# A change to a kernel

A Trainium2 kernel in raw Bass. Each change is traced through the code before it is run; then its result is given, and at the end why.

## The inputs

From the reference program:

~~~python
kernel_name = 'mk_decoder_preln_d2_seqx_r8_81a32a'
~~~

The reference program's inputs, by name, type and shape:

~~~text
x: float32 [4, 512, 128]
ctx_1024: float32 [4, 77, 128]
L0_attn_wq: float32 [128, 1024]
L0_attn_wk: float32 [128, 1024]
L0_attn_wv: float32 [128, 1024]
L0_attn_wo: float32 [1024, 128]
L0_attn_proj: float32 [64, 64]
L0_attn_w1: float32 [128, 512]
L0_attn_b1: float32 [512]
L0_attn_w2: float32 [512, 128]
L0_attn_b2: float32 [128]
L0_attn_g1: float32 [128]
L0_attn_beta1: float32 [128]
L0_attn_g2: float32 [128]
L0_attn_beta2: float32 [128]
L0_xattn_Wq: float32 [128, 128]
L0_xattn_bq: float32 [128]
L0_xattn_Wk: float32 [128, 128]
L0_xattn_bk: float32 [128]
L0_xattn_Wv: float32 [128, 128]
L0_xattn_bv: float32 [128]
L0_ffn_W1: float32 [8, 128, 512]
L0_ffn_b1: float32 [8, 512]
L0_ffn_W2: float32 [8, 512, 128]
L0_ffn_b2: float32 [8, 128]
L0_ffn_Wg: float32 [128, 8]
L0_ffn_bg: float32 [8]
L1_attn_W_in: float32 [128, 512]
L1_attn_conv_w: float32 [256, 1, 4]
L1_attn_conv_b: float32 [256]
L1_attn_W_xproj: float32 [256, 33]
L1_attn_A_log: float32 [256, 16]
L1_attn_D: float32 [256]
L1_attn_W_out: float32 [256, 128]
L1_xattn_Wq: float32 [128, 128]
L1_xattn_Wk: float32 [128, 128]
L1_xattn_Wv: float32 [128, 128]
L1_ffn_Wg: float32 [128, 24]
L1_ffn_W1: float32 [24, 128, 512]
L1_ffn_b1: float32 [24, 512]
L1_ffn_W2: float32 [24, 512, 128]
L1_ffn_b2: float32 [24, 128]
L1_ffn_ln_hid_w: float32 [4, 512]
L1_ffn_ln_hid_b: float32 [4, 512]
L1_ffn_ln_out_w: float32 [128]
L1_ffn_ln_out_b: float32 [128]
~~~

## The kernel

This version passes the check below. Parts that the changes do not touch are left out, as marked.

~~~python
from contextlib import ExitStack
import concourse.bass as bass
# ... lines 3 to 8 stand in the diff
AX = mybir.AxisListType
P = 128
def decoder(nc, a, out, stop=None):
    B, S, D = a["x"].shape
# ... lines 13 to 15 left out
    FF = a["L0_attn_w1"].shape[1]
    FC = FF // P
    SK = a["ctx_1024"].shape[1]
    E0 = a["L0_ffn_W1"].shape[0]
    DI = a["L1_attn_conv_w"].shape[0]
    IC = DI // P
    KC = a["L1_attn_conv_w"].shape[2]
    NS = a["L1_attn_A_log"].shape[1]
    NX = 2 * NS + 1
    E1 = a["L1_ffn_W1"].shape[0]
# ... lines 26 to 29 left out
    with ExitStack() as ctx:
        def sb(name, shape, dt=F32, at=ctx):
            return at.enter_context(nc.sbuf_tensor(name, shape, dt))
        def sem(name):
            return ctx.enter_context(nc.semaphore(name))
        bank = [ctx.enter_context(nc.psum_tensor(f"bank{i}", [P, 512], F32)) for i in range(8)]
        x_all = sb("x_all", [P, B * T, D])
        u_all = sb("u_all", [P, B * T, D])
        ident = sb("ident", [P, P])
        NROWS = 78
        rows = sb("rows", [NROWS, P])
        cols = sb("cols", [P, NROWS])
        tick = sb("tick", [P, 2])
# ... lines 43 to 49 stand in the diff
        def s1(name, shape, dt=F32):
            return sb(name, shape, dt, ph)
        def two(name, shape, dt=F32):
# ... lines 53 to 65 left out
        win = s1("win", [P, 2 * DI])
# ... lines 67 to 87 left out
        hT = two("hT", [P, S])
# ... lines 89 to 116 left out
        xpad = two("xpad", [P, IC, S + KC - 1])
# ... lines 118 to 123 left out
        def part(flat, n, at, rows=P):
# ... lines 125 to 134 left out
        cv = [eb, big[:, 0:2]]
        xc = [rb, big[:, 2:4]]
        sz = [qT, big[:, 4:6]]
# ... lines 138 to 146 left out
        names = ("var_ready rstd_ready ln_ready lnT_done hT_ready v_done v_act v_dve qk_done phi_parts phi_ready "
                 "kt_done ktm_ready state_done state_ready scores_done st_ready apply_done attn_evac atT_done atT_evac "
                 "y_done ff_done ff_ready sc_done sd_ready p_ready pT_done pT_ready lg_done comb_ready combT_done "
                 "combT_ready up_done up_act up_dve acc_done xz_done xp_ready cv_ready xc_ready sz_ready ssm_done ct_done "
                 "xcT_done xcT_ready ct_ready ssm_ready abs_ready u_ready w_ready l_ready db_ready hm_done hm_ready yt_done "
# ... lines 152 to 158 stand in the diff
         y_done, ff_done, ff_ready, sc_done, sd_ready, p_ready, pT_done, pT_ready, lg_done, comb_ready, combT_done,
         combT_ready, up_done, up_act, up_dve, acc_done, xz_done, xp_ready, cv_ready, xc_ready, sz_ready, ssm_done,
         ct_done, xcT_done, xcT_ready, ct_ready, ssm_ready, abs_ready, u_ready, w_ready, l_ready, db_ready, hm_done,
         hm_ready, yt_done, yt_ready, xs_ready, xa_ready, x_free, md_ready, me_ready, x_kept, neg_ready) = [s[n] for n in names]
        VEC_PRE, VEC_STEPS = 2, 190
        N_LN, N_LN_ALL, N_POW, N_Y = 6, 7, 8, 14
# ... lines 165 to 171 stand in the diff
        @block.sync
        def _(sp):
            n = [0]
            def load(dst, src):
                sp.dma_start(dst, src).then_inc(w_in, 16)
# ... lines 177 to 266 left out
        def _(pe):
            mm, tr = nc.tensor.matmul, nc.tensor.transpose
# ... lines 269 to 302 left out
            with pe.Fori(0, B // 2) as pr:
                ps_q, ps_k, ps_s, ps_o, ps_x, ps_t = bank[0], bank[1], bank[2:4], bank[4:6], bank[6], bank[7]
                four, y_bank = (*ps_s, *ps_o), (ps_q, ps_k)
# ... lines 306 to 443 left out
                def experts(q):
# ... lines 445 to 453 left out
                    l.then_inc(combT_done, 1)
                    up(0)
                    pe.wait_ge(combT_ready, pr * 2 + q + 1)
                    if q:
                        pe.wait_ge(acc_done, pr * (2 * E0) + E0)
# ... lines 459 to 461 left out
                    for e in range(E0):
                        if e + 1 < E0:
                            up(e + 1)
                        pe.wait_ge(up_act, at(pr, EXPERTS + q, 2 * 2 * E0, q * 2 * E0 + 2 * e + 2))
                        pe.wait_ge(up_dve, at(pr, EXPERTS + q, 2 * 2 * E0, q * 2 * E0 + 2 * e + 2))
                        if e:
                            pe.wait_ge(acc_done, at(pr, EXPERTS + q, 2 * E0, q * E0 + e))
                        down(q, (ps_k, ps_q)[e % 2], big[:, 4 * (e % 2):4 * (e % 2) + 4, :], e0w2[:, e], FC)
# ... lines 470 to 481 stand in the diff
                                   start=(c == 0), stop=(c == IC - 1))
                    l.then_inc(ssm_done[q], 1)
                    if q:
                        pe.wait_ge(xcT_ready[0], pr * IC + IC)
# ... lines 486 to 493 left out
                def ssm_mean(q):
                    pe.wait_ge(db_ready[q], pr + 1)
                    pe.wait_ge(xcT_ready[q], at(pr, q, IC, IC))
                    for t in range(T):
                        l = mm(ps_s[q][0:NS, 0:DI], dB[q][:, t, :], xcT[q][:, t, :, :], start=(t == 0), stop=(t == T - 1))
                    l.then_inc(hm_done[q], 1)
# ... lines 500 to 506 stand in the diff
                        mm(ps_o[c][:], hmT[q][:, c * P:(c + 1) * P], cT[q][:], start=True, stop=True).then_inc(yt_done[q], 1)
                def ssm_down(q):
                    pe.wait_ge(yt_ready[q], at(pr, q, IC, IC))
                    down(q, y_bank[q], yT[q], wout, IC)
# ... lines 511 to 541 left out
        def _(act):
# ... lines 543 to 570 left out
            with act.Fori(0, B // 2) as pr:
                ps_q, ps_k, ps_s, ps_o, ps_x, ps_t = bank[0], bank[1], bank[2:4], bank[4:6], bank[6], bank[7]
                four, y_bank = (*ps_s, *ps_o), (ps_q, ps_k)
# ... lines 574 to 622 left out
                def cross_probs(q, i):
                    act.wait_ge(pT_done[q], at(pr, q, 2, i + 1))
                    af(pT[q][:], ps_t[0:SK, :], ACT.Copy).then_inc(pT_ready[q], 1)
# ... lines 626 to 630 left out
                def experts(q):
                    act.wait_ge(combT_done, pr * 2 + q + 1)
                    af(combT[q][:], ps_t[0:E0, :], ACT.Copy).then_inc(combT_ready, 1)
                    for e in range(E0):
                        for c in (0, 2):
                            act.wait_ge(up_done, at(pr, EXPERTS + q, 2 * FC * E0, q * FC * E0 + FC * e + c + 1))
# ... lines 637 to 639 left out
                            af(big[:, 4 * (e % 2) + c, :], four[(c + 2) % 4][:], ACT.Relu, bias=cols[:, r:r + 1])\
                                .then_inc(up_act, 1)
# ... lines 642 to 656 stand in the diff
                        af(xcT[q][:, :, 2 * c:2 * c + 2, :], (ps_t, ps_q)[c][:].rearrange("p (t h d) -> p t h d", t=T, d=DH),
                           ACT.Copy).then_inc(xcT_ready[q], 1)
                    act.wait_ge(ct_done[q], pr + 1)
                    af(cT[q][:], ps_k[0:NS, :], ACT.Copy).then_inc(ct_ready[q], 1)
# ... lines 661 to 665 left out
                def ssm_out(q):
                    act.wait_ge(hm_done[q], pr + 1)
                    af(hmT[q][:], ps_s[q][0:NS, 0:DI], ACT.Copy).then_inc(hm_ready[q], 1)
                def keep(q):
                    act.wait_ge(ln_ready[q], at(pr, q, N_LN_ALL, N_LN_ALL))
                    af(x_all[:, bass.ds(pr * (2 * T) + q * T, T), :], xr[q][:], ACT.Copy)
                    af(u_all[:, bass.ds(pr * (2 * T) + q * T, T), :], xh[q][:], ACT.Copy).then_inc(x_kept[q], 1)
# ... lines 673 to 707 left out
        def _(dve):
# ... lines 709 to 716 left out
            with dve.Fori(0, B // 2) as pr:
                ps_q, ps_k, ps_s, ps_o, ps_x, ps_t = bank[0], bank[1], bank[2:4], bank[4:6], bank[6], bank[7]
                four, y_bank = (*ps_s, *ps_o), (ps_q, ps_k)
                def link(ins):
                    n[0] += 1
                    ins.then_inc(vec, 1)
                    dve.wait_ge(vec, pr * VEC_STEPS + VEC_PRE + n[0])
# ... lines 724 to 727 left out
                def moments(q, src, eps=1e-5):
                    for t in range(T):
                        l = v.bn_stats(st[q][:, t, :], src[:, t, :])
                    link(l)
                    v.tensor_copy(tick[:, 0:1], half[:, 0:1])
                    for t in range(T):
                        l = v.bn_aggr(mv[q][:, t, :], st[q][:, t, :])
                    link(l)
                    v.tensor_scalar(ve[q][:], mv[q][:, :, 1], eps, None, ALU.add).then_inc(var_ready[q], 1)
# ... lines 737 to 846 left out
                def experts(q):
                    def hidden(e):
                        for c in (1, 3):
                            dve.wait_ge(up_done, at(pr, EXPERTS + q, 2 * FC * E0, q * FC * E0 + FC * e + c + 1))
# ... lines 851 to 853 left out
                            v.tensor_scalar(big[:, 4 * (e % 2) + c, :], four[(c + 2) % 4][:], cols[:, r:r + 1], 0.0,
                                            ALU.add, ALU.max).then_inc(up_dve, 1)
# ... lines 856 to 858 left out
                    for e in range(E0):
# ... lines 860 to 865 left out
                        l.then_inc(acc_done, 1)
                        dve.wait_ge(acc_done, at(pr, EXPERTS + q, 2 * E0, q * E0 + e + 1))
                    moments(q, xr[q])
# ... lines 869 to 875 stand in the diff
                        for k in range(KC - 1):
                            l = v.scalar_tensor_tensor(cv[q][:, c, :], xpad[q][:, c, k:k + S], convw[:, c, k:k + 1],
# ... lines 878 to 884 stand in the diff
                    x0, neg, u, w, ln, d, z, dl = ssm[q][:, :, 0], *(sp_x[q][:, i, :] for i in (0, 2, 3, 4, 5, 6, 7))
# ... lines 886 to 952 left out
        NG = T
        NT = B * T
        TG = B
        CAP = -(-2 * (B * S // NG) // E1)
        CS = CAP + CAP % 2
        RS = P // 2
        NK = E1 // 2
        EQ = 8
        NQ = E1 // EQ
        WS = E1 * CS
        NF = 7
        assert CS <= RS and EQ * CS <= 512 and NG % 2 == 0
        hd = sb("hd", [P, 2 * NK * FF])
        disp = sb("disp", [P, 2, TG, E1 * RS])
# ... lines 967 to 973 stand in the diff
        b224 = sb("b224", [E1, D])
        lnw = sb("lnw", [P, D])
        lnb = sb("lnb", [P, D])
# ... lines 977 to 980 left out
        slp = sb("slp", [P, TG, 2, 2])
# ... lines 982 to 989 left out
        gate = sb("gate", [P, 2, NK])
# ... lines 991 to 993 left out
        mv6 = sb("mv6", [P, TG, 2])
        ve6 = sb("ve6", [P, TG])
        rs6 = sb("rs6", [P, TG])
        ob = sb("ob", [P, 2, TG, D])
# ... lines 998 to 1004 stand in the diff
        h0 = NT * P + 6 * TW
        i24 = hd[:, h0:h0 + TW].rearrange("p (t e) -> p t e", e=E1)
        i24i = hd[:, h0 + TW:h0 + 2 * TW].bitcast(I32).rearrange("p (t e) -> p t e", e=E1)
        eci = hd[:, h0 + 2 * TW:h0 + 2 * TW + NK].bitcast(I32)
        h1 = h0 + 3 * TW + WS
        oh1b, oh2b = (hd[:, h1 + i * TW:h1 + i * TW + TW // 2].bitcast(BF16).rearrange("p (t e) -> p t e", e=E1)
                      for i in range(2))
        iwi = hd[:, h0 + 3 * TW:h0 + 3 * TW + WS].bitcast(I32)
        def slots(gi, b):
# ... lines 1014 to 1023 stand in the diff
        U_D2 = U_UP + E1
        U_DOWN = U_D2 + 2 * FC * NQ
        U_ALL = U_DOWN + E1 // 4
        VEC2_PRE, VEC2_STEPS = 46, 47
        N_C1 = 2 * TG + 2
        assert U_UP % 2 == 0 and U_D2 % 2 == 0 and U_DOWN % 2 == 0 and U_ALL % 2 == 0
        bg = lambda x: x.rearrange("p (b g) d -> p b g d", g=NG)
        block2 = ctx.enter_context(nc.Block())
        @block2.sync
        def _(sp):
            for dst, src in ((b124[:], a["L1_ffn_b1"]), (b224[:], a["L1_ffn_b2"]), (wg24[:], a["L1_ffn_Wg"]),
                             (lnw[:], a["L1_ffn_ln_out_w"].rearrange("(o d) -> o d", o=1).to_broadcast([P, D])),
                             (lnb[:], a["L1_ffn_ln_out_b"].rearrange("(o d) -> o d", o=1).to_broadcast([P, D]))):
                sp.dma_start(dst, src).then_inc(w2_in, 16)
# ... lines 1038 to 1040 left out
            def load(kind, e, k):
                if kind == 0:
                    src, dst = w_dram[0][:, bass.ds(e, 1), :], ring[:, k:k + 1, :]
                else:
                    src = w_dram[1][:, bass.ds(e, 1), :, :].rearrange("p e c d -> p (e c) d")
                    dst = ring[:, k, :].rearrange("p (c d) -> p c d", c=FC)
                sp.dma_start(dst, src).then_inc(slot_in[k], 16)
            for pair in range(NP2):
                for kind in range(2):
                    used, base = ((pA, pair * U_DOWN + U_UP), (w_used, pair * E1))[kind]
                    if pair or kind:
                        before, last = ((w_used, pair * E1), (pA, pair * U_DOWN + U_UP + E1))[kind]
                        for k in range(NR):
                            sp.wait_ge(before, last - NR + k + 1)
                            load(kind, k, k)
                    with sp.Fori(1, NC) as c:
                        for k in range(NR):
                            sp.wait_ge(used, c * NR + (base - NR + k + 1))
                            load(kind, c * NR + k, k)
        @block2.gpsimd
        def _(pool):
            g_ = nc.gpsimd
            g_.iota(iwi, pattern=[[1, WS]], base=0, channel_multiplier=0)
            g_.iota(eci[0:RS], pattern=[[2, NK]], base=0, channel_multiplier=0).then_inc(k2, 1)
            pool.wait_ge(k2, 1)
            g_.iota(eci[RS:P], pattern=[[2, NK]], base=1, channel_multiplier=0).then_inc(k2, 1)
            pool.wait_ge(k2, 2)
            g_.iota(i24i, pattern=[[0, NT], [1, E1]], base=0, channel_multiplier=0)
            g_.memset(one[:], 1.0)
            g_.memset(tri[:], 1.0).then_inc(k2, 1)
# ... lines 1071 to 1088 stand in the diff
        @block2.tensor
        def _(pe):
            mm, tr = nc.tensor.matmul, nc.tensor.transpose
# ... lines 1092 to 1113 left out
            pe.wait_ge(r2_ready, 1)
            with pe.Fori(0, NP2) as pg:
                def bank_a(u):
                    if u >= 4:
                        pe.wait_ge((evA_act, evA_dve)[u % 2], pg * (U_ALL // 2) + (u - 4) // 2 + 1)
                    return bank[u % 4]
                pe.wait_ge(pair_act, pg + 1)
                pe.wait_ge(pair_dve, pg + 1)
                for gi in range(2):
                    for b in range(TG):
                        l = tr(bank[4 + gi][0:E1, b * P:(b + 1) * P], combp[:, b, gi, :], ident[:])
                    l.then_inc(cT_done, 1)
                for gi in range(2):
                    pe.wait_ge(disp_ready, pg * 2 + gi + 1)
# ... lines 1128 to 1135 stand in the diff
                        for b in range(TG):
                            hot = disp[:, gi, b, :].bitcast(BF16).rearrange("p (s h) -> p s h", h=2)[:, :, 1]
# ... lines 1138 to 1186 stand in the diff
                pe.wait_ge(pads_ready, pg + 1)
                for e in range(E1):
                    if e % 4 == 0:
                        ps = bank_a(U_DOWN + e // 4)
                    pe.wait_ge(slot_in[e % NR], (pg * (2 * E1 // NR) + (E1 // NR + e // NR + 1)) * 16)
                    for c in range(FC):
# ... lines 1193 to 1210 stand in the diff
            for i in (0, 2):
                act.wait_ge(uT_done, i + 1)
                af(uT[:, i * 512:(i + 1) * 512], bank[i][:], ACT.Copy).then_inc(uT_act, 1)
# ... lines 1214 to 1216 left out
            with act.Fori(0, NP2) as pg:
                two = bass.ds(pg * 2, 2)
                def taken(u):
# ... lines 1220 to 1246 stand in the diff
                    r = gi * FC + c
# ... lines 1248 to 1253 stand in the diff
                    for gi in range(2):
                        for par in range(2):
# ... lines 1256 to 1265 stand in the diff
                        .rearrange("p b g d -> p (b g) d")
                    act.dma_start(dst, ob[:, gi, :, :]).then_inc(out_done, 16)
                act.wait_ge(out_done, pg * 32 + 32)
        @block2.vector
        def _(dve):
            v = nc.vector
            n = [0]
            def link0(ins):
                n[0] += 1
                ins.then_inc(vec2, 1)
                dve.wait_ge(vec2, n[0])
# ... lines 1277 to 1332 left out
            v.tensor_copy(t1, t2).then_inc(r2_ready, 1)
            dve.wait_ge(r2_ready, 1)
            assert n[0] == VEC2_PRE, n
            n[0] = 0
            with dve.Fori(0, NP2) as pg:
                two = bass.ds(pg * 2, 2)
                def link(ins):
                    n[0] += 1
                    ins.then_inc(vec2, 1)
                    dve.wait_ge(vec2, pg * VEC2_STEPS + VEC2_PRE + n[0])
                def taken(u):
                    dve.wait_ge(pA, pg * U_DOWN + u + 1)
# ... lines 1345 to 1350 stand in the diff
                              .rearrange("p g c -> p (g c)"))
                v.tensor_copy(lbp[:], cols[:, R_LB:R_LB + NG * FC].rearrange("p (g c) -> p g c", c=FC)[:, two, :]
# ... lines 1353 to 1364 stand in the diff
                v.tensor_copy(cT24[:, 1, :], bank[5][0:E1, :]).then_inc(cT_dve, 1)
                for m in range(1, 2 * NQ, 2):
                    gi, q = m // NQ, m % NQ
                    v.tensor_copy(xT[:, q * EQ:(q + 1) * EQ, gi, 0:CS],
                                  taken(U_DISP + m)[:, 0:EQ * CS].rearrange("p (e s) -> p e s", s=CS))\
                        .then_inc(evA_dve, 1)
# ... lines 1371 to 1381 left out
                link(v.tensor_tensor(gs[:], gs[:], gt[:], ALU.subtract))
                v.tensor_tensor(gate[:], gate[:], gs[:], ALU.add).then_inc(gate_ready, 1)
                for e in range(1, E1, 2):
# ... lines 1385 to 1399 stand in the diff
                    link(l)
                    v.tensor_copy(tick[:, 0:1], half[:, 0:1])
                    for b in range(len(src)):
                        l = v.bn_aggr(mv6[:, b, :], st6[:, b, :])
                    link(l)
# ... lines 1405 to 1419 stand in the diff
                    o = d2T[:, c, q * EQ:(q + 1) * EQ, gi, 0:CS]
# ... lines 1421 to 1427 stand in the diff
                        for par in range(2):
# ... lines 1429 to 1439 stand in the diff
                        l = v.tensor_scalar(zb[:, b, :], zb[:, b, :], mv6[:, b, 0:1], rs6[:, b:b + 1],
                                            ALU.subtract, ALU.mult)
# ... lines 1442 to 1444 left out
                    v.tensor_tensor(ob[:, gi, :, :], zb, bg(x_all[:])[:, :, bass.ds(pg * 2 + gi, 1), :]
                                    .rearrange("p b g d -> p (b g) d"), ALU.add).then_inc(o_ready, 1)
# ... lines 1447 to 1463 left out
~~~

## The check

Each version is built for the chip and then run in the instruction-level simulator with its race detector on. The run must end, and the outputs must be finite and agree with the reference within bounds. A version can fail by a data race, a semaphore race, a deadlock, NaN or inf, wrong values, a read of memory that it has not written, or a refusal by the build. The simulator fills memory that was never written with NaN and refuses most reads of bytes that still belong to an earlier tile.

## Change 1, to the kernel above

~~~diff
--- before.py
+++ after.py
@@ -3,6 +3,7 @@
 from concourse import mybir
 F32 = mybir.dt.float32
 BF16 = mybir.dt.bfloat16
+F32R = mybir.dt.float32r
 I32 = mybir.dt.int32
 ALU = mybir.AluOpType
 ACT = mybir.ActivationFunctionType
@@ -43,7 +44,7 @@
         half = sb("half", [P, T])
         R_AB1, R_EB1, R_G1, R_BE1, R_G2, R_BE2, R_BQ, R_BK, R_CB, R_DS, R_LW, R_LB = (
             0, 4, 36, 37, 38, 39, 40, 41, 42, 44, 46, 62)
-        NR = 8
+        NR = 6
         ring = sb("ring", [P, NR, FF])
         slot_in = [sem(f"slot_in{k}") for k in range(NR)]
         ph = ctx.enter_context(ExitStack())
@@ -152,7 +153,7 @@
                  "yt_ready xs_ready xa_ready x_free md_ready me_ready x_kept neg_ready").split()
         in_turn = ("v_done v_act v_dve qk_done phi_parts phi_ready neg_ready kt_done ktm_ready state_done "
                            "state_ready scores_done st_ready apply_done attn_evac atT_done atT_evac ff_done ff_ready up_done "
-                           "up_act up_dve acc_done combT_done combT_ready").split()
+                           "up_act up_dve acc_done combT_done combT_ready xz_done xp_ready sz_ready cv_ready xc_ready").split()
         s = {n: sem(n) if n in in_turn else [sem(f"{n}_{q}") for q in range(2)] for n in names}
         (var_ready, rstd_ready, ln_ready, lnT_done, hT_ready, v_done, v_act, v_dve, qk_done, phi_parts, phi_ready,
          kt_done, ktm_ready, state_done, state_ready, scores_done, st_ready, apply_done, attn_evac, atT_done, atT_evac,
@@ -165,7 +166,7 @@
         LN_ATT, LN_FFN, LN_X0, LN_MOE, LN_SSM, LN_X1 = range(6)
         Y_WO, Y_FFN, Y_X0, Y_BIAS, Y_E, Y_SSM, Y_X1 = 0, 1, 2, 3, 4, 4 + E0, 5 + E0
         W_DMAS = 38
-        ATTENTION, EXPERTS = 2, 4
+        ATTENTION, EXPERTS, STATE_SPACE = 2, 4, 6
         def at(pr, step, n, k):
             return (pr + step) * n + (k - step * n) if step else pr * n + k
         block = ph.enter_context(nc.Block())
@@ -470,12 +471,12 @@
                 def ssm_in(q):
                     to_features(q, LN_SSM)
                     if q:
-                        pe.wait_ge(xp_ready[0], pr * IC + IC)
-                        pe.wait_ge(sz_ready[0], pr * IC + IC)
+                        pe.wait_ge(xp_ready, at(pr, STATE_SPACE, 2 * IC, IC))
+                        pe.wait_ge(sz_ready, at(pr, STATE_SPACE, 2 * IC, IC))
                     for c in range(4):
-                        mm(four[c][:], win[:, c * P:(c + 1) * P], hT[q][:], start=True, stop=True).then_inc(xz_done[q], 1)
+                        mm(four[c][:], win[:, c * P:(c + 1) * P], hT[q][:], start=True, stop=True).then_inc(xz_done, 1)
                 def ssm_proj(q):
-                    pe.wait_ge(xc_ready[q], at(pr, q, IC, IC))
+                    pe.wait_ge(xc_ready, at(pr, STATE_SPACE + q, 2 * IC, q * IC + IC))
                     for t in range(T):
                         for c in range(IC):
                             l = mm((ps_x, ps_s[1])[q][:, t * NX:(t + 1) * NX], xc[q][:, c, t * P:(t + 1) * P], wxp[:, c, :],
@@ -500,7 +501,7 @@
                 def ssm_out(q):
                     pe.wait_ge(ct_ready[q], pr + 1)
                     pe.wait_ge(hm_ready[q], pr + 1)
-                    pe.wait_ge(sz_ready[q], at(pr, q, IC, IC))
+                    pe.wait_ge(sz_ready, at(pr, STATE_SPACE + q, 2 * IC, q * IC + IC))
                     if q:
                         pe.wait_ge(yt_ready[0], pr * IC + IC)
                     for c in range(IC):
@@ -642,15 +643,15 @@
                 def ssm_in(q):
                     features(q, LN_SSM)
                     for c in range(IC):
-                        act.wait_ge(xz_done[q], at(pr, q, 4, c + 1))
-                        af(xpad[q][:, c, KC - 1:], four[c][:], ACT.Copy).then_inc(xp_ready[q], 1)
+                        act.wait_ge(xz_done, at(pr, STATE_SPACE + q, 2 * 4, q * 4 + c + 1))
+                        af(xpad[q][:, c, KC - 1:], four[c][:], ACT.Copy).then_inc(xp_ready, 1)
                     for c in range(IC):
-                        act.wait_ge(xz_done[q], at(pr, q, 4, IC + c + 1))
-                        af(sz[q][:, c, :], four[IC + c][:], ACT.Silu).then_inc(sz_ready[q], 1)
+                        act.wait_ge(xz_done, at(pr, STATE_SPACE + q, 2 * 4, q * 4 + IC + c + 1))
+                        af(sz[q][:, c, :], four[IC + c][:], ACT.Silu).then_inc(sz_ready, 1)
                 def ssm_conv(q):
                     for c in range(IC):
-                        act.wait_ge(cv_ready[q], at(pr, q, IC, c + 1))
-                        af(xc[q][:, c, :], cv[q][:, c, :], ACT.Silu).then_inc(xc_ready[q], 1)
+                        act.wait_ge(cv_ready, at(pr, STATE_SPACE + q, 2 * IC, q * IC + c + 1))
+                        af(xc[q][:, c, :], cv[q][:, c, :], ACT.Silu).then_inc(xc_ready, 1)
                 def ssm_proj(q):
                     act.wait_ge(xcT_done[q], pr + 1)
                     for c in range(IC):
@@ -869,7 +870,7 @@
                     normalize(q, xh[q], xr[q], 5).then_inc(ln_ready[q], 1)
                 def ssm_conv(q):
                     for c in range(IC):
-                        dve.wait_ge(xp_ready[q], at(pr, q, IC, c + 1))
+                        dve.wait_ge(xp_ready, at(pr, STATE_SPACE + q, 2 * IC, q * IC + c + 1))
                         r = R_CB + c
                         link(v.tensor_scalar(cv[q][:, c, :], xpad[q][:, c, KC - 1:KC - 1 + S], convw[:, c, KC - 1:KC],
                                              cols[:, r:r + 1], ALU.mult, ALU.add))
@@ -878,7 +879,7 @@
                                                        cv[q][:, c, :], ALU.mult, ALU.add)
                             if k < KC - 2:
                                 link(l)
-                        l.then_inc(cv_ready[q], 1)
+                        l.then_inc(cv_ready, 1)
                 def ssm_proj(q):
                     dve.wait_ge(ssm_done[q], pr + 1)
                     link(v.tensor_copy(ssm[q][:].rearrange("p t n -> p (t n)"), (ps_x, ps_s[1])[q][:, 0:T * NX]))
@@ -967,7 +968,6 @@
         dT = sb("dT", [P, NK, TG * P])
         xT = sb("xT", [P, E1, 2, RS])
         ht = sb("ht", [P, 2, TG, FF])
-        ug = sb("ug", [P, TG, 2, D])
         iw = sb("iw", [P, WS])
         cT24 = sb("cT24", [E1, 2, TG * P])
         b124 = sb("b124", [E1, FF])
@@ -998,7 +998,17 @@
         sv = sb("sv", [P, 16, NT])
         hd2 = hd[:].rearrange("p (g k f) -> p g k f", g=2, k=NK)
         d2T = hd[:].rearrange("p (c e g s) -> p c e g s", c=FC, e=E1, g=2)
-        yv = ht[:].rearrange("p g t f -> p (g t f)")[:, 0:2 * NK * D].rearrange("p (g k d) -> p g k d", g=2, k=NK)
+        xT_f = xT[:].rearrange("p e g s -> p (e g s)")
+        hn = xT_f[:, 0:2 * FF].rearrange("p (n f) -> p n f", n=2)
+        yv = xT_f.rearrange("p (g k d) -> p g k d", g=2, k=NK)
+        assert NK * D == E1 * RS
+        ug_parts = [dT[:].rearrange("p k t -> p (k t)")[:, i * TG * 2 * D:(i + 1) * TG * 2 * D]
+                    .rearrange("p (b g d) -> p b g d", b=TG, g=2) for i in range(2)]
+        ht_parts = [ht[:], dT[:, 0:2 * TG, :].rearrange("p (i b) f -> p i b f", i=2)]
+        NR_HD = 2
+        hd_parts = sb("hd_parts", [P, NR_HD, 2, FF])
+        dT_last = hd[:, 0:NK * TG * P].rearrange("p (k t) -> p k t", k=NK)
+        dTs = (dT[:], dT[:], dT[:], dT_last)
         uT = hd[:, 0:NT * P]
         TW = NT * E1
         tmp = [hd[:, NT * P + i * TW:NT * P + (i + 1) * TW].rearrange("p (t e) -> p t e", e=E1) for i in range(6)]
@@ -1014,10 +1024,12 @@
             return disp[:, gi, b, :].rearrange("p (e s) -> p e s", s=RS)[:, :, 0:CS]
         names = ("w2_in k2 uT_done uT_act uT_dve lg2_done lgd_ready lge_ready oh_ready loc_done pair_act pair_dve "
                  "disp_ready cT_done cT_act cT_dve pA evA_act evA_dve gt_done gate_ready dt_done dt_act dt_dve "
-                 "c1_done hv_ready hr_ready ht_ready pads_ready w_used o_ready r2_ready vec2").split()
+                 "c1_done hv_ready hr_ready ht_ready pads_ready w_used o_ready r2_ready vec2 hi_ready lo_ready hd_used "
+                 "xpads_ready hn_ready hh_ready yg_ready").split()
         (w2_in, k2, uT_done, uT_act, uT_dve, lg2_done, lgd_ready, lge_ready, oh_ready, loc_done, pair_act, pair_dve,
          disp_ready, cT_done, cT_act, cT_dve, pA, evA_act, evA_dve, gt_done, gate_ready, dt_done, dt_act, dt_dve,
-         c1_done, hv_ready, hr_ready, ht_ready, pads_ready, w_used, o_ready, r2_ready, vec2) = [
+         c1_done, hv_ready, hr_ready, ht_ready, pads_ready, w_used, o_ready, r2_ready, vec2, hi_ready, lo_ready,
+         hd_used, xpads_ready, hn_ready, hh_ready, yg_ready) = [
              sem(x) for x in names]
         NP2 = NG // 2
         U_DISP, U_UP = 0, 2 * NQ
@@ -1071,18 +1083,23 @@
             pool.wait_ge(k2, 3)
             g_.affine_select(out=tri[:], in_=tri[:], compare_op=ALU.is_gt, fill=0.0, base=0, pattern=[[1, P]],
                              channel_multiplier=-1)
-            g_.memset(xT[:, :, :, CS:RS], 0.0)
             for gi in range(2):
                 for b in range(TG):
-                    l = g_.memset(disp[:, gi, b, :].rearrange("p (e s) -> p e s", s=RS)[:, :, CS:RS], 0.0)
+                    l = g_.memset(disp[:, gi, b, :].rearrange("p (e s) -> p e s", s=RS)[:, :, CS:RS].bitcast(F32R), 0.0)
             l.then_inc(k2, 1)
             with pool.Fori(0, NP2) as pg:
+                g_.memset(xT[:, :, :, CS:RS], 0.0).then_inc(xpads_ready, 1)
                 for m in range(2 * TG):
                     pool.wait_ge(hv_ready, pg * (2 * TG + 2) + (m + 1))
                     g_.tensor_tensor(rs6[:, 0:1], ve6[:, 0:1], half[:, 0:1], ALU.pow).then_inc(hr_ready, 1)
                 pool.wait_ge(c1_done, pg * N_C1 + 2 * TG)
                 g_.tensor_tensor(tick[:, 1:2], half[:, 0:1], half[:, 0:1], ALU.add)
                 g_.memset(d2T[:, :, :, :, CS:RS].rearrange("p c e g s -> p (c e g) s"), 0.0).then_inc(pads_ready, 1)
+                for q in range(E1 // 4):
+                    pool.wait_ge((evA_act, evA_dve)[q % 2], pg * (U_ALL // 2) + (U_DOWN + q) // 2 + 1)
+                    y = yv[:, :, 2 * q:2 * q + 2, :]
+                    g_.tensor_tensor(y, y, gate[:, :, 2 * q:2 * q + 2].unsqueeze(3).to_broadcast([P, 2, 2, D]),
+                                     ALU.mult).then_inc(yg_ready, 1)
                 for m in range(2):
                     pool.wait_ge(hv_ready, pg * (2 * TG + 2) + (2 * TG + m + 1))
                     g_.tensor_tensor(rs6[:], ve6[:], half[:, 0:TG], ALU.pow).then_inc(hr_ready, 1)
@@ -1128,8 +1145,10 @@
                     for q in range(NQ):
                         ps = bank_a(U_DISP + gi * NQ + q)
                         for b in range(TG):
-                            l = mm(ps[:, 0:EQ * CS], ug[:, b, gi, :], slots(gi, b)[:, q * EQ:(q + 1) * EQ, :],
-                                   start=(b == 0), stop=(b == TG - 1))
+                            for i in range(2):
+                                l = mm(ps[:, 0:EQ * CS], ug_parts[i][:, b, gi, :].bitcast(F32R),
+                                       slots(gi, b)[:, q * EQ:(q + 1) * EQ, :].bitcast(F32R),
+                                       start=(b == 0 and i == 0), stop=(b == TG - 1 and i == 1))
                         l.then_inc(pA, 1)
                 for gi in range(2):
                     for k in range(NK):
@@ -1138,49 +1157,63 @@
                             l = mm(bank[6 + gi][:, k * NF:(k + 1) * NF], hot[:, k * P:(k + 1) * P], ftp[:, b, gi, :],
                                    start=(b == 0), stop=(b == TG - 1))
                     l.then_inc(gt_done, 1)
+                def slots_to_rows(i, gi, k):
+                    m = i * NK + k
+                    if m < 2:
+                        pe.wait_ge((cT_act, cT_dve)[k], pg + 1)
+                    else:
+                        pe.wait_ge((dt_act, dt_dve)[k % 2], pg * 2 * NK + (m - 2) // 2 + 1)
+                    for b in range(TG):
+                        l = tr(bank[4 + k % 2][:, b * P:(b + 1) * P], disp[:, gi, b, k * P:(k + 1) * P], ident[:])
+                    l.then_inc(dt_done, 1)
                 pe.wait_ge(evA_act, pg * (U_ALL // 2) + U_UP // 2)
                 pe.wait_ge(evA_dve, pg * (U_ALL // 2) + U_UP // 2)
+                pe.wait_ge(xpads_ready, pg + 1)
                 for e in range(E1):
                     ps = bank_a(U_UP + e)
                     pe.wait_ge(slot_in[e % NR], (pg * (2 * E1 // NR) + (e // NR + 1)) * 16)
                     mm(ps[:], xT[:, e, :, :], ring[:, e % NR, :], start=True, stop=True).then_inc(pA, 1)
-                def slots_to_rows(i, gi):
-                    for k in range(NK):
-                        m = i * NK + k
-                        if i == 0 and k < 2:
-                            pe.wait_ge((cT_act, cT_dve)[k], pg + 1)
-                        elif k < 2:
-                            pe.wait_ge((dt_act, dt_dve)[k], pg * 2 * NK + i * NK // 2)
-                        else:
-                            pe.wait_ge((dt_act, dt_dve)[k % 2], pg * 2 * NK + (m - 2) // 2 + 1)
-                        for b in range(TG):
-                            l = tr(bank[4 + k % 2][:, b * P:(b + 1) * P], disp[:, gi, b, k * P:(k + 1) * P], ident[:])
-                        l.then_inc(dt_done, 1)
-                    pe.wait_ge(dt_act, pg * 2 * NK + (i + 1) * NK // 2)
-                    pe.wait_ge(dt_dve, pg * 2 * NK + (i + 1) * NK // 2)
+                    if e % 2:
+                        slots_to_rows(0, 0, e // 2)
                 for gi in range(2):
-                    slots_to_rows(gi, gi)
+                    acc = bank[4 * gi:4 * gi + 4]
                     if gi == 0:
-                        pe.wait_ge(gate_ready, pg + 1)
                         pe.wait_ge(evA_act, pg * (U_ALL // 2) + U_D2 // 2)
                         pe.wait_ge(evA_dve, pg * (U_ALL // 2) + U_D2 // 2)
+                        pe.wait_ge(gate_ready, pg + 1)
+                    else:
+                        pe.wait_ge(dt_act, pg * 2 * NK + NK)
+                        pe.wait_ge(dt_dve, pg * 2 * NK + NK)
                     for b in range(TG):
-                        m = gi * TG + b
-                        if m >= 2:
-                            pe.wait_ge(ht_ready, pg * 2 * TG + m - 1)
-                        ps = bank[6 + b % 2]
-                        mm(ps[:], cT24[:, gi, b * P:(b + 1) * P], b124[:], start=True, stop=False)
-                        for k in range(NK):
-                            l = mm(ps[:], dT[:, k, b * P:(b + 1) * P], hd2[:, gi, k, :], start=False, stop=(k == NK - 1))
-                        l.then_inc(c1_done, 1)
+                        mm(acc[b][:], cT24[:, gi, b * P:(b + 1) * P], b124[:], start=True, stop=False)
+                    for k in range(NK):
+                        m = gi * NK + k
+                        pe.wait_ge((dt_act, dt_dve)[k % 2], pg * 2 * NK + m // 2 + 1)
+                        pe.wait_ge(hi_ready, pg * 2 * NK + m + 1)
+                        pe.wait_ge(lo_ready, pg * 2 * NK + m + 1)
+                        for b in range(TG):
+                            for i in range(2):
+                                l = mm(acc[b][:], dT[:, k, b * P:(b + 1) * P].bitcast(F32R),
+                                       hd_parts[:, m % NR_HD, i, :].bitcast(F32R),
+                                       start=False, stop=(k == NK - 1 and i == 1))
+                            if k == NK - 1:
+                                l.then_inc(c1_done, 1)
+                        if k < NK - 1:
+                            l.then_inc(hd_used, 1)
+                        if gi == 0 and k:
+                            slots_to_rows(1, 1, k - 1)
+                    if gi == 0:
+                        slots_to_rows(1, 1, NK - 1)
                 for gi in range(2):
                     pe.wait_ge(ht_ready, pg * 2 * TG + (gi + 1) * TG)
                     for c in range(FC):
                         for q in range(NQ):
                             ps = bank_a(U_D2 + (gi * FC + c) * NQ + q)
                             for b in range(TG):
-                                l = mm(ps[:, 0:EQ * CS], ht[:, gi, b, c * P:(c + 1) * P],
-                                       slots(gi, b)[:, q * EQ:(q + 1) * EQ, :], start=(b == 0), stop=(b == TG - 1))
+                                for i in range(2):
+                                    l = mm(ps[:, 0:EQ * CS], ht_parts[gi][:, i, b, c * P:(c + 1) * P].bitcast(F32R),
+                                           slots(gi, b)[:, q * EQ:(q + 1) * EQ, :].bitcast(F32R),
+                                           start=(b == 0 and i == 0), stop=(b == TG - 1 and i == 1))
                             l.then_inc(pA, 1)
                 pe.wait_ge(evA_act, pg * (U_ALL // 2) + U_DOWN // 2)
                 pe.wait_ge(evA_dve, pg * (U_ALL // 2) + U_DOWN // 2)
@@ -1193,18 +1226,24 @@
                         l = mm(ps[:, (e % 4) * P:(e % 4 + 1) * P], d2T[:, c, e, :, :],
                                ring[:, e % NR, c * P:(c + 1) * P], start=(c == 0), stop=(c == FC - 1))
                     l.then_inc(w_used, 1)
+                    if e % 2:
+                        slots_to_rows(2, 0, e // 2)
+                pe.wait_ge(yg_ready, pg * (E1 // 4) + E1 // 4)
                 for gi in range(2):
-                    slots_to_rows(2 + gi, gi)
-                    if gi == 0:
-                        pe.wait_ge(evA_act, pg * (U_ALL // 2) + U_ALL // 2)
-                        pe.wait_ge(evA_dve, pg * (U_ALL // 2) + U_ALL // 2)
+                    pe.wait_ge(dt_act, pg * 2 * NK + (3 + gi) * NK // 2)
+                    pe.wait_ge(dt_dve, pg * 2 * NK + (3 + gi) * NK // 2)
                     ps = bank[6 + gi]
                     for b in range(TG):
                         o = ps[:, b * P:(b + 1) * P]
                         mm(o, cT24[:, gi, b * P:(b + 1) * P], b224[:], start=True, stop=False)
                         for k in range(NK):
-                            l = mm(o, dT[:, k, b * P:(b + 1) * P], yv[:, gi, k, :], start=False, stop=(k == NK - 1))
-                    l.then_inc(c1_done, 1)
+                            l = mm(o, dTs[2 + gi][:, k, b * P:(b + 1) * P], yv[:, gi, k, :], start=False,
+                                   stop=(k == NK - 1))
+                        if b == TG - 1:
+                            l.then_inc(c1_done, 1)
+                        if gi == 0:
+                            for k in range(b * NK // TG, (b + 1) * NK // TG):
+                                slots_to_rows(3, 1, k)
         @block2.scalar
         def _(act):
             af = nc.scalar.activation
@@ -1220,27 +1259,48 @@
                     act.wait_ge(pA, pg * U_DOWN + u + 1)
                     return bank[u % 4]
                 act.wait_ge(r2_ready, 1)
-                af(ug[:], bg(u_all[:])[:, :, two, :], ACT.Copy).then_inc(pair_act, 1)
+                af(ug_parts[0].bitcast(F32R), bg(u_all[:])[:, :, two, :], ACT.Copy).then_inc(pair_act, 1)
                 act.wait_ge(cT_done, pg * 2 + 1)
                 af(cT24[:, 0, :], bank[4][0:E1, :], ACT.Copy).then_inc(cT_act, 1)
                 for n in range(0, 2 * NQ, 2):
                     gi, q = n // NQ, n % NQ
                     af(xT[:, q * EQ:(q + 1) * EQ, gi, 0:CS],
                        taken(U_DISP + n)[:, 0:EQ * CS].rearrange("p (e s) -> p e s", s=CS), ACT.Copy).then_inc(evA_act, 1)
+                def rows(i, gi, k):
+                    act.wait_ge(dt_done, pg * 4 * NK + (i * NK + k + 1))
+                    dst = dTs[i][:, k, :]
+                    af(dst.bitcast(F32R) if i < 3 else dst, bank[4][:], ACT.Copy).then_inc(dt_act, 1)
                 for e in range(0, E1, 2):
                     ps = taken(U_UP + e)
                     af(hd2[0:RS, 0, e // 2, :], ps[0:RS, :], ACT.Copy)
                     af(hd2[0:RS, 1, e // 2, :], ps[RS:P, :], ACT.Copy).then_inc(evA_act, 1)
-                def rows(i, gi):
-                    for k in range(0, NK, 2):
-                        act.wait_ge(dt_done, pg * 4 * NK + (i * NK + k + 1))
-                        if k == 0:
-                            act.wait_ge(gate_ready, pg + 1)
-                            if i:
-                                act.wait_ge(c1_done, pg * N_C1 + (0, TG, 2 * TG, 2 * TG + 1)[i])
-                        af(dT[:, k, :], bank[4][:], ACT.Copy, scale=gate[:, gi, k:k + 1]).then_inc(dt_act, 1)
-                rows(0, 0)
-                rows(1, 1)
+                    if e % 4 == 0:
+                        rows(0, 0, e // 2)
+                def split(gi, k):
+                    m = gi * NK + k
+                    if m >= NR_HD:
+                        g, kk = divmod(m - NR_HD, NK)
+                        if kk == NK - 1:
+                            act.wait_ge(c1_done, pg * N_C1 + TG)
+                        else:
+                            act.wait_ge(hd_used, pg * 2 * (NK - 1) + (g * (NK - 1) + kk + 1))
+                    af(hd_parts[:, m % NR_HD, 0, :].bitcast(F32R), hd2[:, gi, k, :], ACT.Copy,
+                       scale=gate[:, gi, k:k + 1]).then_inc(hi_ready, 1)
+                def hidden_part(m):
+                    gi, b = m // TG, m % TG
+                    act.wait_ge(hn_ready, pg * 2 * TG + m + 1)
+                    af(ht_parts[gi][:, 0, b, :].bitcast(F32R), hn[:, m % 2, :], ACT.Copy).then_inc(hh_ready, 1)
+                act.wait_ge(gate_ready, pg + 1)
+                act.wait_ge(evA_dve, pg * (U_ALL // 2) + U_D2 // 2)
+                for k in range(NK):
+                    split(0, k)
+                    if k >= 2 and k % 2 == 0:
+                        rows(1, 1, k - 2)
+                rows(1, 1, NK - 2)
+                for k in range(NK):
+                    split(1, k)
+                    if k % 2 == 0 and 2 <= k < 2 + 2 * TG:
+                        hidden_part((k - 2) // 2)
                 act.wait_ge(c1_done, pg * N_C1 + 2 * TG)
                 for n in range(0, 2 * FC * NQ, 2):
                     gi, c, q = n // (FC * NQ), n // NQ % FC, n % NQ
@@ -1248,6 +1308,8 @@
                     af(d2T[:, c, q * EQ:(q + 1) * EQ, gi, 0:CS],
                        taken(U_D2 + n)[:, 0:EQ * CS].rearrange("p (e s) -> p e s", s=CS), ACT.Relu,
                        scale=lwp[:, r:r + 1], bias=lbp[:, r:r + 1]).then_inc(evA_act, 1)
+                    if n < 2 * TG:
+                        hidden_part(TG + n // 2)
                 def outputs_of_experts(q):
                     act.wait_ge(w_used, pg * E1 + 4 * q + 4)
                     ps = bank[(U_DOWN + q) % 4][:].rearrange("p (k two d) -> p k two d", two=2, d=D)
@@ -1256,10 +1318,12 @@
                             l = af(yv[par * RS:(par + 1) * RS, gi, 2 * q:2 * q + 2, :],
                                    ps[gi * RS:(gi + 1) * RS, :, par, :], ACT.Copy)
                     l.then_inc(evA_act, 1)
-                for q in range(0, E1 // 4, 2):
-                    outputs_of_experts(q)
-                for gi in range(2):
-                    rows(2 + gi, gi)
+                for q in range(E1 // 4):
+                    rows(2, 0, 2 * q)
+                    if q % 2 == 0:
+                        outputs_of_experts(q)
+                for k in range(0, NK, 2):
+                    rows(3, 1, k)
                 for gi in range(2):
                     act.wait_ge(o_ready, pg * 2 + gi + 1)
                     dst = out.rearrange("b (g p) d -> p b g d", p=P)[:, :, bass.ds(pg * 2 + gi, 1), :]\
@@ -1345,6 +1409,10 @@
                     return bank[u % 4]
                 def over(col, w):
                     return col.unsqueeze(2).to_broadcast([P, TG, w])
+                def rows(i, gi, k):
+                    dve.wait_ge(dt_done, pg * 4 * NK + (i * NK + k + 1))
+                    dst = dTs[i][:, k, :]
+                    v.tensor_copy(dst.bitcast(F32R) if i < 3 else dst, bank[5][:]).then_inc(dt_dve, 1)
                 v.tensor_copy(slp[:], bg(sl[:])[:, :, two, :])
                 v.tensor_copy(ftp[:], bg(ft[:])[:, :, two, :])
                 v.tensor_copy(lwp[:], cols[:, R_LW:R_LW + NG * FC].rearrange("p (g c) -> p g c", c=FC)[:, two, :]
@@ -1353,12 +1421,14 @@
                               .rearrange("p g c -> p (g c)"))
                 v.tensor_copy(combp[:], bg(comb24[:])[:, :, two, :]).then_inc(pair_dve, 1)
                 dve.wait_ge(pair_dve, pg + 1)
+                dve.wait_ge(pair_act, pg + 1)
+                v.tensor_tensor(ug_parts[1].bitcast(F32R), bg(u_all[:])[:, :, two, :], ug_parts[0], ALU.subtract)
                 for gi in range(2):
                     for b in range(TG):
-                        l = v.tensor_scalar(slots(gi, b), iw[:].rearrange("p (e s) -> p e s", s=CS), slp[:, b, gi, 0:1], None, ALU.is_equal)
+                        l = v.tensor_scalar(slots(gi, b).bitcast(F32R), iw[:].rearrange("p (e s) -> p e s", s=CS), slp[:, b, gi, 0:1], None, ALU.is_equal)
                     link(l)
                     for b in range(TG):
-                        l = v.scalar_tensor_tensor(slots(gi, b), iw[:].rearrange("p (e s) -> p e s", s=CS), slp[:, b, gi, 1:2],
+                        l = v.scalar_tensor_tensor(slots(gi, b).bitcast(F32R), iw[:].rearrange("p (e s) -> p e s", s=CS), slp[:, b, gi, 1:2],
                                                    slots(gi, b), ALU.is_equal, ALU.add)
                     l.then_inc(disp_ready, 1)
                 dve.wait_ge(cT_done, pg * 2 + 2)
@@ -1385,15 +1455,8 @@
                     ps = taken(U_UP + e)
                     v.tensor_copy(hd2[RS:P, 0, e // 2, :], ps[0:RS, :])
                     v.tensor_copy(hd2[RS:P, 1, e // 2, :], ps[RS:P, :]).then_inc(evA_dve, 1)
-                def rows(i, gi):
-                    for k in range(1, NK, 2):
-                        dve.wait_ge(dt_done, pg * 4 * NK + (i * NK + k + 1))
-                        if k == 1:
-                            dve.wait_ge(gate_ready, pg + 1)
-                            if i:
-                                dve.wait_ge(c1_done, pg * N_C1 + (0, TG, 2 * TG, 2 * TG + 1)[i])
-                        v.tensor_scalar(dT[:, k, :], bank[5][:], gate[:, gi, k:k + 1], None, ALU.mult)\
-                            .then_inc(dt_dve, 1)
+                    if e % 4 == 3:
+                        rows(0, 0, e // 2)
                 def moments(src, m):
                     for b, x in enumerate(src):
                         l = v.bn_stats(st6[:, b, :], x)
@@ -1405,15 +1468,31 @@
                     k = len(src)
                     v.tensor_scalar(ve6[:, 0:k], mv6[:, 0:k, 1], 1e-6, None, ALU.add).then_inc(hv_ready, 1)
                     dve.wait_ge(hr_ready, pg * N_C1 + m + 1)
-                for gi in range(2):
-                    rows(gi, gi)
-                    for b in range(TG):
-                        m = gi * TG + b
-                        dve.wait_ge(c1_done, pg * N_C1 + m + 1)
-                        ps = bank[6 + b % 2]
-                        moments([ps[:]], m)
-                        v.tensor_scalar(ht[:, gi, b, :], ps[:], mv6[:, 0, 0:1], rs6[:, 0:1], ALU.subtract, ALU.mult)\
-                            .then_inc(ht_ready, 1)
+                def split(gi, k):
+                    m = gi * NK + k
+                    dve.wait_ge(hi_ready, pg * 2 * NK + m + 1)
+                    v.scalar_tensor_tensor(hd_parts[:, m % NR_HD, 1, :].bitcast(F32R), hd2[:, gi, k, :],
+                                           gate[:, gi, k:k + 1], hd_parts[:, m % NR_HD, 0, :],
+                                           ALU.mult, ALU.subtract).then_inc(lo_ready, 1)
+                def hidden_norm(m):
+                    gi, b = m // TG, m % TG
+                    dve.wait_ge(c1_done, pg * N_C1 + m + 1)
+                    moments([bank[m][:]], m)
+                    v.tensor_scalar(hn[:, m % 2, :], bank[m][:], mv6[:, 0, 0:1], rs6[:, 0:1], ALU.subtract, ALU.mult)\
+                        .then_inc(hn_ready, 1)
+                    dve.wait_ge(hh_ready, pg * 2 * TG + m + 1)
+                    v.tensor_tensor(ht_parts[gi][:, 1, b, :].bitcast(F32R), hn[:, m % 2, :], ht_parts[gi][:, 0, b, :],
+                                    ALU.subtract).then_inc(ht_ready, 1)
+                dve.wait_ge(evA_act, pg * (U_ALL // 2) + U_D2 // 2)
+                for k in range(NK):
+                    split(0, k)
+                    if k >= 3 and k % 2:
+                        rows(1, 1, k - 2)
+                rows(1, 1, NK - 1)
+                for k in range(NK):
+                    split(1, k)
+                    if k % 2 == 0 and 2 <= k < 2 + 2 * TG:
+                        hidden_norm((k - 2) // 2)
                 for m in range(1, 2 * FC * NQ, 2):
                     gi, c, q = m // (FC * NQ), m // NQ % FC, m % NQ
                     r = gi * FC + c
@@ -1421,7 +1500,12 @@
                     link(v.tensor_scalar(o, taken(U_D2 + m)[:, 0:EQ * CS].rearrange("p (e s) -> p e s", s=CS),
                                          lwp[:, r:r + 1], lbp[:, r:r + 1], ALU.mult, ALU.add))
                     v.tensor_scalar(o, o, 0.0, None, ALU.max).then_inc(evA_dve, 1)
-                for q in range(1, E1 // 4, 2):
+                    if m < 2 * TG:
+                        hidden_norm(TG + m // 2)
+                for q in range(E1 // 4):
+                    rows(2, 0, 2 * q + 1)
+                    if q % 2 == 0:
+                        continue
                     dve.wait_ge(w_used, pg * E1 + 4 * q + 4)
                     ps = bank[(U_DOWN + q) % 4][:].rearrange("p (k two d) -> p k two d", two=2, d=D)
                     for gi in range(2):
@@ -1429,11 +1513,13 @@
                             l = v.tensor_copy(yv[par * RS:(par + 1) * RS, gi, 2 * q:2 * q + 2, :],
                                               ps[gi * RS:(gi + 1) * RS, :, par, :])
                     l.then_inc(evA_dve, 1)
+                for k in range(1, NK, 2):
+                    rows(3, 1, k)
                 for gi in range(2):
-                    rows(2 + gi, gi)
                     dve.wait_ge(c1_done, pg * N_C1 + 2 * TG + gi + 1)
                     zb = ob[:, gi]
-                    link(v.tensor_tensor(zb, bank[6 + gi][:].rearrange("p (b d) -> p b d", b=TG), ug[:, :, gi, :],
+                    link(v.tensor_tensor(zb, bank[6 + gi][:].rearrange("p (b d) -> p b d", b=TG), bg(u_all[:])[:, :, bass.ds(pg * 2 + gi, 1), :]
+                                         .rearrange("p b g d -> p (b g) d"),
                                          ALU.add))
                     moments([zb[:, b, :] for b in range(TG)], 2 * TG + gi)
                     for b in range(TG):
~~~

### Trace

1. Hunks in order.
- `F32R` is added. `NR` 8→6 shrinks `ring` and `slot_in`.
- `xz_done xp_ready sz_ready cv_ready xc_ready` become single semaphores, waited on through `STATE_SPACE`.
- `ug` is removed. `hn` and `yv` alias `xT`; `ug_parts` and `ht_parts[1]` alias `dT`; `dT_last` aliases `hd`; `hd_parts` is new. Seven semaphores are added.
- Pool: the `xT` pads are set in each pair, the `disp` pads as F32R, and `yv` is multiplied by `gate`.
- PE: hi/lo F32R matmuls, `acc = bank[4*gi:4*gi+4]`, and interleaved `slots_to_rows` on banks 4 and 5.
- ACT and DVE: `rows`, `split`, `hidden_part` and `hidden_norm`; the final add reads `u_all`.

2. Sizes. The code's shapes fit TG=4, D=128, FF=512, FC=4, E1=24, T=4. So NG=4, NK=12, NQ=3, CS=44, RS=64, U_UP=6, U_D2=30, U_DOWN=54, U_ALL=60, N_C1=10. `hd_parts` is 2·2·512·4 = 8192 B. `ring` loses 4096 B and `ug` loses 4·2·128·4 = 4096 B, so the net is 0. Semaphores: 5 pairs made single frees 5, `slot_in` frees 2, and 7 are added, net 0. Neither space nor semaphores grow.

3. Do the merged semaphores still count correctly? `at(pr, s, n, k)` equals pr·n+k for any s. For q=1, c=1, `xz_done` needs 8pr+6, which is the second matmul of the second half. `xp_ready`, `sz_ready` and `xc_ready` are incremented only by ACT, `cv_ready` only by DVE, `xz_done` only by PE, each by IC or 4 per q. The call order is left out; with q 0 before q 1, which the `if q:` waits imply, each count has one meaning.

4. Ring with NR=6. Slot e%6 waits `(pg*8 + e//6 + 1)*16`, and the down pass adds 4. SP reloads c=1, k=0 at pA ≥ 6+6−6+1 = 7, which is e=0 done. At c=3, k=5 it needs 24, which is e=17 done. Correct. The definition of `NC` is left out.

5. Do the `ug_parts` in `dT[:,0:4]` survive until used? ACT writes part 0 with `pair_act`. DVE waits for it and writes part 1 before `disp_ready`, for which PE waits. The first `rows(0,0,0)` write waits for `dt_done`, incremented by PE after e=1 of the up loop, behind all dispatch matmuls. The Trainium skill says that matmuls complete in program order. In pair 1 ACT rewrites part 0 only after `o_ready`, which follows the last `c1_done`. Closed.

6. `xT` has three lives. Pads: Pool's memset in pair 1 follows its wait for `hv_ready` 10, which DVE posts after c1_done 10, the last `yv` read. PE waits on `xpads_ready`. `hn[:, m%2]` is first written after c1_done 1, hence after every up matmul. `hn` slot 0 is rewritten at m=2, after `hh_ready` 1, when ACT has read it. `yv` is written after `w_used`, which is behind PE's wait on `ht_ready` 8, so `hn` is dead. Closed.

7. `split`. Who orders ACT's read of its own `hd2` writes? Reads k=0 and 1 were written at e=0 and 2; `bank_a(10)` and `bank_a(12)` waited for those evacuations and ACT then took u=10 and 12. Reads k≥2 wait on `hd_used`, incremented by PE after `evA_act` 15. DVE's split reads its own half behind `hi_ready`, which ACT posts after `evA_dve` 15. The same chain covers `gate`. Closed.

8. Slots of `hd_parts`. m=2 waits hd_used 1, m=12 waits 11, m=13 waits c1_done 4, m=14 waits hd_used 12, m=23 waits 21. PE posts 11 per gi, with the twelfth k marked by `c1_done`. Each wait names the reader of m−2.

9. Can the interleave of `slots_to_rows(1,1,k-1)` hang? PE k=3 issues row 2 (m=14) and needs dt_act 7, which is `rows(1,1,0)`, run on ACT after `split(0,2)`. That split needs hd_used 1 and that row needs the transpose issued after PE k=1. Both are earlier. At the end, m=23 needs dt_dve 11, i.e. `rows(1,1,9)`, after DVE's `split(0,11)`, which needs ACT's split at hd_used 10. No cycle. Row k−1 overwrites `dT` only after PE's reads of k−1.

10. The up loop: ACT at e=0 blocks in `rows(0,0,0)` for PE e=1, which needs `bank_a(7)`, evA_dve 2, already posted by dispatch. At e=4 it needs PE e=5, `bank_a(11)`, evA_dve 4, from DVE e=1. DVE `rows(0,0,11)` comes at e=23. Fine.

11. Banks. gi=0 accumulates in 0–3 after evA 15 on both sides while transposes use 4 and 5. gi=1 takes 4–7 after dt_act and dt_dve reach 12 in the pair; 6 and 7 were released by `gate_ready`. D2 reuses 0–3 after ht_ready 4. Down-loop transposes reuse 4 and 5 after ht_ready 8. No reader shares a bank with a writer.

12. Hidden normalisation in D2. DVE runs m=1 and then `hidden_norm(4)`, which needs hh_ready 5 from ACT's `hidden_part(4)` after n=0. PE issues units 0–11 of gi=0 before waiting ht_ready 8. Unit 4 needs only the evacuation of unit 0, done before ACT blocks. Progress holds. `ht_parts[1]` in `dT[:,0:8]` is written after c1_done reaches 8. DVE reads its own `hn` behind `hh_ready`.

13. Down and output. `rows(2,0,k)` overwrites `ht_parts[1]` after the down loop has begun, behind D2. Down q=4 (u=58) needs evA_act 28, which is q=0's output. Pool's wait for q=0 is 28 and for q=1 `evA_dve` 28, both correct; q=5 gives 30. PE waits yg_ready 6. `dT_last` overlays `d2T` c=0,1, and its transposes come after the last down matmul. PE waits for 18 and then 24 on both `dt` semaphores; the b-loop covers k=0..11 in threes. Pair 1's `hd2` writes follow PE's gi=1 reads.

14. `VEC2_STEPS` = 47: `hidden_norm` keeps two links for each of eight moments, and `split` and `rows` have none. The `hv_ready` total stays 10.

15. F32R operands. Every producer of `disp`, `ug_parts`, `dT` (i<3), `hd_parts` and both `ht_parts` writes through `.bitcast(F32R)`, including the `disp` pads. `dT_last` and `yv` go to fp32 matmuls. PSUM outputs are fp32 and at most 512 wide. Whether the build dislikes a Pool memset of that dtype, the Trainium skill does not say.

16. Values. `gate` was a scale on `dT` per slot row; it now scales `hd2` and `yv` on the same slot row, and one-hot values are exact in F32R. The lo part is the remainder of the same product, so hi+lo keeps accuracy. Pad rows are zero through `xpads_ready` and `pads_ready`.

17. No fault was found. The riskiest new access is ACT's read of its own `hd2` rows in `split`, closed from m=2 on by `act.wait_ge(hd_used, ...)` behind PE's `evA_act` wait. The remaining doubt lies in left-out users of the merged semaphores and in dtype rules. The forecast is a pass.

Verdict before the run: it passes the check (chance of passing: 83 in 100).

### Result

The version was refused by the build.

~~~text
AssertionError: memset: ap has dtype dt.float32r, which MEMSET cannot write (the compiler back end fails NEFF generation with NCC_IXCG864, an ISA check); memset a float32 bitcast of the access pattern instead, ap.bitcast(dt.float32), which fills it with the constant's float32 bits (a float32r matmul truncates the low 12 mantissa bits of whatever the tile holds)
  line 1547, in kernel: decoder(nc, args, out)
  line 1072, in decoder: @block2.gpsimd
  line 1088, in _: l = g_.memset(disp[:, gi, b, :].rearrange("p (e s) -> p e s", s=RS)[:, :, CS:RS].bitcast(F32R), 0.0)
~~~

## Trying a fix

The build refuses a `memset` whose output has dtype `float32r`, which MEMSET cannot write; NCC_IXCG864 is the code the message gives for the later back-end refusal. The output comes from the Pool line `l = g_.memset(disp[:, gi, b, :]...[:, :, CS:RS].bitcast(F32R), 0.0)`, where change 1 put the bitcast on a float32 tile. Step 15 left this dtype as a doubt. A repair can write the same zeros as float32. No F32R matmul needs these bytes in the other dtype: `slots(gi, b)` ends at `CS`, and only the transposes and the bf16 view `hot`, neither F32R, read columns `CS:RS`. The writers of `slots` keep their F32R outputs. The other printed memsets (`xT`, `d2T`, `one`, `tri`) have no such bitcast, so one line is the whole slip.

~~~diff
--- before.py
+++ after.py
@@ -1086,5 +1086,5 @@
             for gi in range(2):
                 for b in range(TG):
-                    l = g_.memset(disp[:, gi, b, :].rearrange("p (e s) -> p e s", s=RS)[:, :, CS:RS].bitcast(F32R), 0.0)
+                    l = g_.memset(disp[:, gi, b, :].rearrange("p (e s) -> p e s", s=RS)[:, :, CS:RS], 0.0)
             l.then_inc(k2, 1)
             with pool.Fori(0, NP2) as pg:
~~~

The memset again writes float32 zeros to the same bytes, so its refusal goes; semaphores, counts and space stay as they were. The new risk is a dtype rule that judges the producers of `disp` by the whole tensor rather than by the columns an F32R matmul reads. The refusal also came before the PE, ACT and DVE blocks were built, so a second fault there may have been hidden. The printed waits hold up, so a pass is more likely. Chance of passing: 77 in 100.

The patched version passed the check.

The run confirms that the refusal is gone and that the patched version passes in the simulator; it was not run on a chip. The patch cures the fault for the check and gives up no overlap and no float32r matmul. "before the PE, ACT and DVE blocks were built" is true of `block2` only: the blocks of the first part, under `block`, stand before the refused line.

## Why change 1 failed

The deciding rule comes from the message: a memset may not write through a float32r access pattern. The refusal falls while the Pool block of `block2` is traced, so no data value or order of events matters. Before the change the same call filled the same bytes through the float32 view of `disp`, and the rule was never met.

On a chip. The build refuses this version, so no program exists and nothing reaches a chip.

The trace in hindsight. Step 15 went wrong. It listed "including the `disp` pads" among the float32r producers as if that settled their legality. It then left open whether the build dislikes such a Pool memset, and step 17 folded the doubt into "dtype rules" before forecasting a pass. The instruction singled out was the right one, but the doubt was given too little weight.

The diff isolates it: it is the only memset given a float32r view, while the other float32r destinations in the diff are written by `af`, `tensor_copy`, `tensor_scalar`, `tensor_tensor` or `scalar_tensor_tensor`. The `xT` and `d2T` memsets stay float32. Step 15 also did not compare readers: no float32r matmul reads the pad columns of `disp`.

The counts in steps 2, 8 and 9, recounted, hold, and the patched version passed with those lines unchanged.

To carry over. When a change adds `.bitcast(F32R)` to destinations, check each writing opcode on its own: a memset may not write through a float32r access pattern. The message's remedy is to memset the float32 view, which holds also for bytes that a float32r matmul reads; the matmul then truncates the low 12 mantissa bits, which leaves a zero as it is.
